# A change to a kernel

A Trainium2 kernel in raw Bass. Each change is traced through the code before it is run; then its result is given, and at the end why.

## The inputs

From the reference program:

~~~python
kernel_name = 'mk_metaformer_d1_conv_nhwc256_r2_977fab'
~~~

The reference program's inputs, by name, type and shape:

~~~text
x: float32 [4, 32, 32, 128]
L0_conv_w_offset: float32 [3, 3, 128, 27]
L0_conv_b_offset: float32 [27]
L0_conv_filt: float32 [128, 128, 3, 3]
L0_ffn_gate_w: float32 [128, 8]
L0_ffn_gate_b: float32 [8]
L0_ffn_W1: float32 [8, 128, 256]
L0_ffn_b1: float32 [8, 256]
L0_ffn_W2: float32 [8, 256, 128]
L0_ffn_b2: float32 [8, 128]
~~~

## The kernel

This version passes the check below. Parts that the changes do not touch are left out, as marked.

~~~python
from contextlib import ExitStack
import concourse.bass as bass
from concourse import mybir
F32 = mybir.dt.float32
BF16 = mybir.dt.bfloat16
I32 = mybir.dt.int32
U32 = mybir.dt.uint32
ALU = mybir.AluOpType
ACT = mybir.ActivationFunctionType
AX_X = mybir.AxisListType.X
P = 128
IMAGES, SIDE = 4, 32
C = 128
TAPS = 9
OFFS = 3 * TAPS
TILE = 4
TILES = SIDE // TILE
BANDS = IMAGES * SIDE // TILE
BPI = BANDS // IMAGES
REACH = 2
HALO = REACH + 1
WIN = TILE + 2 * HALO
# ... lines 23 to 25 left out
HATS = 2 * WIN
# ... lines 27 to 29 left out
TT = TILE * TILE
UNITS = [512, 512, 128]
GROUPS = [3, 3, 2]
EXPERTS, HID = 8, 256
# ... lines 34 to 49 left out
T_RANK, T_REGION, T_THRESH = 0, EXPERTS, 2 * EXPERTS
# ... lines 51 to 53 left out
T_COLS = T_BLKROW + BLOCKS
# ... lines 55 to 57 left out
SLOW_LINKS = 55
# ... lines 59 to 102 left out
def program(nc, x_rows, x_tiles, w_offset, b_offset, filt, gate_w, gate_b, experts,
            rel, spread, fold, base, ident, before, table, dest, padding, out):
    with ExitStack() as ctx:
        def sb(name, shape, dt=F32):
            return ctx.enter_context(nc.sbuf_tensor(name, shape, dt))
        def sem(name):
            return ctx.enter_context(nc.semaphore(name))
# ... lines 110 to 121 left out
        table_sb = sb("table_sb", [P, T_COLS])
# ... lines 123 to 128 left out
        gb_sb = sb("gb_sb", [P, EXPERTS])
# ... lines 130 to 137 left out
        x1 = sb("x1", [P, BANDS, C])
        xnT = sb("xnT", [C, 2, SIDE + 2, SIDE + 2])
        offs = sb("offs", [P, BANDS, OFFS])
        mask = sb("mask", [P, BANDS, TAPS, 2])
        top_all = sb("top_all", [P, BANDS, EXPERTS])
# ... lines 143 to 150 left out
        dist = sb("dist", [P, 2, TAPS * HATS])
        tent = sb("tent", [P, 2, TAPS * HATS])
        hat = sb("hat", [P, 2, TAPS * HATS])
# ... lines 154 to 159 left out
        samp = sb("samp", [C, 2, TAPS, P])
        st1 = sb("st1", [P, 2, 6])
        mv1 = sb("mv1", [P, 2, 2])
# ... lines 163 to 180 left out
        lg = sb("lg", [P, 2, EXPERTS])
        top = sb("top", [P, 2, EXPERTS])
        topi = sb("topi", [P, 2, EXPERTS], U32)
        chosen = sb("chosen", [P, 2, 2, EXPERTS])
        both = sb("both", [P, 2, EXPERTS], BF16)
        seen = sb("seen", [P, 2, EXPERTS], BF16)
        place = sb("place", [P, EXPERTS])
        placed = sb("placed", [P, 2, EXPERTS])
        slot_f = sb("slot_f", [P, 2])
        slot = sb("slot", [P, 2, 2], U32)
# ... lines 191 to 214 left out
        bank = [ctx.enter_context(nc.psum_tensor(f"bank{n}", [P, 512], F32)) for n in range(8)]
        bank4b = bank[4][:, :].bitcast(BF16)
        S_ = {}
        for name in (
            "settled tables_ready zeroed border_written x_in_0 x_in_1 x_in_2 x_in_3 x1_loaded experts_loaded early_loaded consts_loaded "
# ... lines 220 to 226 stand in the diff
            "rows_in_0 rows_in_1 rows_in_2 rows_in_3 w_in_0 w_in_1 w_in_2 w_in_3 rowsT_psum rowsT_ready h_psum h_ready y_psum2 to_ready y_done "
            "back_0 back_1 back_2 back_3 sent_0 sent_1 sent_2 sent_3 scaled res_step res_ready stored_0 stored_1 stored_2 stored_3"
        ).split():
            S_[name] = sem(name)
        s = type("Sems", (), S_)
# ... lines 232 to 240 stand in the diff
            return turn * RING + place, place % RING, turn + place // RING
        TURNS = BLOCKS // RING
        REST = BLOCKS - TURNS * RING
        def block_loop(eng, step):
            for place in range(RING):
                step(0, place)
            with eng.Fori(1, TURNS) as turn:
                for place in range(RING):
                    step(turn, place)
            for place in range(REST):
                step(TURNS, place)
        def previous(turn, place):
            return (turn - 1, RING - 1) if place == 0 else (turn, place - 1)
        def is_first(turn, place):
            return isinstance(turn, int) and turn * RING + place == 0
        def is_last(turn, place):
            return isinstance(turn, int) and turn * RING + place == BLOCKS - 1
# ... lines 258 to 265 left out
        def rows_of(ap, n):
            return ap.rearrange("(one o) -> one o", one=1).broadcast_to([P, n])
        def write_padding(eng, e, written):
            row = eng.value_load(pad_row[0:1, e:e + 1], min_val=e * REGION, max_val=e * REGION + P * BANDS)
            eng.dma_start(routed[bass.ds(row, BLOCK), :].rearrange("(j p) w -> p j w", p=P),
                          padding_sb[:, :, :].bitcast(F32)).then_inc(written, 16)
        def is_far(eng):
            eng.wait_ge(s.far_ready, 1)
            return eng.value_load(far[0:1, 0:1], min_val=0, max_val=1)
        def at_least(eng, semaphore, value):
            if not isinstance(value, int) or value > 0:
                eng.wait_ge(semaphore, value)
        @block.sync
        def _(sp):
# ... lines 280 to 317 left out
            def load_windows(b, par, image, row):
                at_least(sp, s.samp_psum, 3 * (b - 1))
                for t in range(TILES):
                    sp.dma_start(xwin[:, par, t, :], xpad[image, bass.ds(row, WIN), TILE * t:TILE * t + WIN, :]
                                 ).then_inc((s.win_even, s.win_odd)[par], 16)
            load_windows(0, 0, 0, 0)
            load_windows(1, 1, 0, TILE)
            sp.dma_start(x1[:, :, :], x_tiles.rearrange("b p c -> p b c")).then_inc(s.x1_loaded, 16)
# ... lines 326 to 375 left out
            sp.wait_ge(s.scat_even, 32 * (BANDS // 2))
            sp.wait_ge(s.scat_odd, 32 * (BANDS // 2))
# ... lines 378 to 401 left out
        def _(pool):
# ... lines 403 to 408 left out
            nc.gpsimd.memset(mask[:, :, :, :], 1.0).then_inc(s.zeroed, 1)
            nc.gpsimd.memset(hat3[:, :, TAPS, :], 0.0).then_inc(s.zeroed, 1)
            nc.gpsimd.memset(every_sb[:, :], 1.0).then_inc(s.zeroed, 1)
            nc.gpsimd.memset(seen[:, 0, :], 0.0).then_inc(s.zeroed, 1)
# ... lines 413 to 417 left out
            def distances(b, par):
# ... lines 419 to 421 left out
                nc.gpsimd.tensor_tensor(d, o.broadcast_to([P, TAPS, 2, WIN]), r, ALU.add
                                        ).then_inc(s.dist_ready, 1)
# ... lines 424 to 432 left out
            def pack(b, par):
                pool.wait_ge(s.xn2_ready, b + 1)
                settle(pool)
                at_least(pool, (s.scat_even, s.scat_odd)[par], (b // 2) * 32 if isinstance(b, int) else (b - par) * 16)
                if not isinstance(b, int):
                    settle(pool)
                nc.gpsimd.tensor_copy(payload[:, par, :, 0:C], xn2[:, par, :].unsqueeze(1).broadcast_to([P, 2, C])
                                      ).then_inc(s.payload_ready, 1)
                nc.gpsimd.tensor_copy(payload[:, par, :, C:C + 1].bitcast(I32), dest_sb[:, b, :].unsqueeze(2)
                                      ).then_inc(s.payload_ready, 1)
            def scatter(b, par):
                pool.wait_ge(s.slot_ready, b + 1)
                settle(pool)
                pool.wait_ge(s.payload_ready, b * 2 + 2)
                settle(pool)
                for c2 in range(2):
                    nc.gpsimd.indirect_dma_start(
                        routed, bass.IndirectOffsetOnAxis(slot[:, par, c2:c2 + 1], 0), payload[:, par, c2, :], None
                    ).then_inc((s.scat_even, s.scat_odd)[par], 16)
# ... lines 452 to 458 left out
            with pool.If(flag):
                def gather(b, par):
                    pool.wait_ge(s.idx_ready, b + 1)
                    settle(pool)
# ... lines 463 to 470 left out
                    gather(b, b)
                with pool.Fori(1, BANDS // 2) as i:
                    gather(i * 2, 0)
# ... lines 474 to 480 stand in the diff
                    if not known or b >= 3:
                        scatter(b - 3, 1 - par)
                    if not known or b >= 2:
# ... lines 484 to 496 stand in the diff
                pack(BANDS - 1, 1)
                scatter(BANDS - 1, 1)
# ... lines 499 to 501 left out
            def send(turn, place):
# ... lines 503 to 505 left out
                settle(pool)
# ... lines 507 to 511 left out
            with pool.Fori(0, TURNS) as turn:
# ... lines 513 to 517 left out
        def _(act):
# ... lines 519 to 530 left out
            def evacuate_xnT(m):
                at_least(act, s.conv_psum, (m - 1) * 2)
                for h in range(2):
                    act.wait_ge(s.xnT_psum, m * 2 + h + 1)
                    nc.scalar.activation(xnT[:, m % 2, 1 + 16 * h:17 + 16 * h, 1:1 + SIDE], image_view(bank[h][:, :]),
# ... lines 536 to 544 left out
            def mask_image(m):
                act.wait_ge(s.offs_ready, m + 1)
                bands = slice(m * BPI, (m + 1) * BPI)
                nc.scalar.activation(mask[:, bands, :, 1], offs[:, bands, 2 * TAPS:], ACT.Sigmoid).then_inc(s.mask_ready, 1)
# ... lines 549 to 561 left out
            def hi_part(b, par):
                act.wait_ge(s.hat_ready, b + 1)
# ... lines 564 to 571 left out
            def copy_y(b, par, u):
                act.wait_ge(s.y_psum, b * 3 + u + 1)
                at_least(act, s.S_ready, b * 3 + u - 1)
                slot, n = (par + u) % 2, UNITS[u]
                nc.scalar.activation(ysp[:, slot, 0:n], bank[slot][0:Q, 0:n], ACT.Copy).then_inc(s.y_ready, 1)
            def sample_view(par, g):
                t0 = sum(GROUPS[:g])
                return samp[:, par, :, :].rearrange("c k (t p) -> c t k p", t=TILES)[:, t0:t0 + GROUPS[g]]
            def evacuate_samples(b, par, g):
                at_least(act, s.e_psum, b - 1)
                act.wait_ge(s.samp_psum, b * 3 + g + 1)
                nc.scalar.activation(
                    sample_view(par, g),
                    bank[5 + (par + g) % 2][:, 0:GROUPS[g] * TAPS * TT].rearrange(
                        "c (t k p) -> c t k p", k=TAPS, p=TT), ACT.Copy).then_inc(s.samp_act, 1)
            def std_band(b, par):
                act.wait_ge(s.mean1_ready, b + 1)
                nc.scalar.activation(sd1[:, par:par + 1], mv1[:, par, 1:2], ACT.Sqrt,
                                     bias=eps_t[:, :]).then_inc(s.std1_ready, 1)
            def evacuate_tokens(b, par):
                act.wait_ge(s.t_psum, b + 1)
                nc.scalar.activation(xn2T[:, par, :], bank[4][:, 0:P], ACT.Copy).then_inc(s.xn2T_ready, 1)
# ... lines 594 to 599 left out
            with act.If(flag):
                with act.Fori(0, BANDS // 2) as i:
                    for par in range(2):
                        b = i * 2 + par
                        for k in range(TAPS):
                            act.wait_ge(s.g_psum, b * TAPS + k + 1)
                            nc.scalar.activation(samp[:, par, k, :], bank[k % 2][:, 0:P], ACT.Copy
                                                 ).then_inc(s.samp_slow, 1)
# ... lines 608 to 635 stand in the diff
            act.wait_ge(s.pad_ready, 1)
            for e in range(SP_PADS, EXPERTS - POOL_PADS):
                write_padding(act, e, s.pads_written)
            def evacuate_rows(turn, place):
                i, slot, uses = block_at(turn, place)
                act.wait_ge(s.rowsT_psum, i + 1)
                at_least(act, s.h_psum, i - (RING - 1))
                nc.scalar.activation(rowsT[:, slot, :], bank[slot][:, 0:BLOCK], ACT.Copy).then_inc(s.rowsT_ready, 1)
            def gelu(turn, place):
                i, slot, uses = block_at(turn, place)
                act.wait_ge(s.h_psum, i + 1)
                at_least(act, s.y_psum2, i - (RING - 1))
                for h in range(HALVES):
                    nc.scalar.activation(hid[:, slot, h, :], bank[RING + slot][:, h * BLOCK:(h + 1) * BLOCK], ACT.Gelu,
# ... lines 650 to 667 left out
        def _(dve):
            def stats_image(m):
                dve.wait_ge(x_arrived[m], 16)
                bands = range(m * BPI, (m + 1) * BPI)
                for b in bands:
                    last = nc.vector.bn_stats(st8[:, b, :], x_nat[:, b, :])
                last.then_inc(s.dve_stat8, 1)
                dve.wait_ge(s.dve_stat8, m + 1)
                for b in bands:
                    nc.vector.bn_aggr(mv8[:, b, :], st8[:, b, :]).then_inc(s.stats8, 1)
            def normalise_image(m):
# ... lines 679 to 682 left out
                for b in bands:
                    last = nc.vector.tensor_scalar(x_nat[:, b, :], x_nat[:, b, :], mv8[:, b, 0:1],
                                                   rs8[:, b:b + 1], ALU.subtract, ALU.mult)
                last.then_inc(s.xn_ready, 1)
            def offsets_image(m):
                dve.wait_ge(s.fold_psum, m * 2 + 2)
                bands = slice(m * BPI, (m + 1) * BPI)
                nc.vector.tensor_tensor(
                    offs[:, bands, :], bank[5][:, 0:BPI * OFFS].rearrange("p (b o) -> p b o", o=OFFS),
                    boff_sb[:, :].unsqueeze(1).broadcast_to([P, BPI, OFFS]), ALU.add).then_inc(s.offs_ready, 1)
# ... lines 693 to 696 left out
                nc.vector.tensor_tensor(within.rearrange("p (b o) -> p b o", b=BPI), o, o, ALU.mult
                                        ).then_inc(s.near_ready, 1)
                dve.wait_ge(s.near_ready, 3 * m + 1)
                nc.vector.tensor_scalar(within, within, float(REACH * REACH), None, ALU.is_le
# ... lines 701 to 719 stand in the diff
                dve.wait_ge(s.x_psum, b * 3 + u + 1)
# ... lines 721 to 743 stand in the diff
                dve.wait_ge(s.dve_rstd, b + 1)
                at_least(dve, s.t_psum, b - 1)
                at_least(dve, s.payload_ready, 2 * (b - 1))
# ... lines 747 to 791 stand in the diff
            dve.wait_ge(s.early_loaded, 16 * 4)
            for m in range(IMAGES - 1):
# ... lines 794 to 801 stand in the diff
                                    ALU.is_lt).then_inc(s.far_ready, 1)
            dve.wait_ge(s.mask_ready, IMAGES)
            dve.wait_ge(s.consts_loaded, 16 * N_CONSTS)
            dve.wait_ge(s.x1_loaded, 16)
            flag = is_far(dve)
            with dve.If(flag):
                def gathered_band(b, par):
                    n = [0]
                    def link(ins, total=SLOW_LINKS):
# ... lines 811 to 814 left out
                    link(nc.vector.tensor_tensor(pos[:, :], offs[:, b, 0:2 * TAPS], base_sb[:, 0:2 * TAPS], ALU.add))
                    link(nc.vector.tensor_scalar(pos[:, :], pos[:, :], 1.0, float(PADDED - 2), ALU.max, ALU.min))
                    link(nc.vector.tensor_copy(posi[:, :], pos[:, :]))
                    link(nc.vector.tensor_copy(posf[:, :], posi[:, :]))
                    link(nc.vector.tensor_tensor(over[:, :], posf[:, :], pos[:, :], ALU.is_gt))
                    link(nc.vector.tensor_tensor(low[:, :], posf[:, :], over[:, :], ALU.subtract))
                    fr1 = frac[:, :, 1, :]
                    link(nc.vector.tensor_tensor(fr1, pos[:, :].rearrange("p (a k) -> p a k", a=2),
                                                 low[:, :].rearrange("p (a k) -> p a k", a=2), ALU.subtract))
                    link(nc.vector.tensor_scalar(frac[:, :, 0, :], fr1, -1.0, 1.0, ALU.mult, ALU.add))
                    link(nc.vector.scalar_tensor_tensor(line[:, :], low[:, 0:TAPS], float(PADDED),
                                                        low[:, TAPS:2 * TAPS], ALU.mult, ALU.add))
                    for c4 in range(4):
                        link(nc.vector.tensor_scalar(cell[:, c4, :], line[:, :], base_sb[:, 2 * TAPS:2 * TAPS + 1],
                                                     float((c4 // 2) * PADDED + c4 % 2), ALU.add, ALU.add))
                    nc.vector.tensor_copy(idx[:, :, :], cell[:, :, :]).then_inc(s.idx_ready, 1)
                    for a in range(2):
                        link(nc.vector.tensor_tensor(wx[:, a, :], frac[:, 1, a, :], mask[:, b, :, 1], ALU.mult))
                    for c4 in range(4):
                        link(nc.vector.tensor_tensor(cw[:, c4, :], frac[:, 0, c4 // 2, :], wx[:, c4 % 2, :], ALU.mult))
                    dve.wait_ge(s.gathered, b * (16 * 4 * TAPS) + 16 * 4 * TAPS)
                    for k in range(TAPS):
                        link(nc.vector.tensor_scalar(gsum[:, k, :], corner[:, 0, k, :], cw[:, 0, k:k + 1], None,
                                                     ALU.mult))
                    for c4 in range(1, 4):
                        for k in range(TAPS):
                            link(nc.vector.scalar_tensor_tensor(gsum[:, k, :], corner[:, c4, k, :],
                                                                cw[:, c4, k:k + 1], gsum[:, k, :],
                                                                ALU.mult, ALU.add))
# ... lines 844 to 854 stand in the diff
                with dve.Fori(1, BANDS // 2) as i:
# ... lines 856 to 894 stand in the diff
                m[0] += 1
                dve.wait_ge(s.plan_step, m[0])
            def row_of(first, n):
                return table_sb[0:1, first:first + n]
            n_thr = P * BANDS // BLOCK
            dve.wait_ge(s.count_psum, 1)
            then(nc.vector.tensor_copy(count[:, :], bank[6][0:1, 0:EXPERTS]))
            nc.vector.tensor_tensor(pad_row[:, :], count[:, :], row_of(T_REGION, EXPERTS), ALU.add
                                    ).then_inc(s.pad_ready, 1)
            then(nc.vector.tensor_tensor(over_t[:, :, :], count[:, :].unsqueeze(2).broadcast_to([1, EXPERTS, n_thr]),
                                         row_of(T_THRESH, n_thr).unsqueeze(1).broadcast_to([1, EXPERTS, n_thr]),
                                         ALU.is_gt))
            then(nc.vector.tensor_reduce(nblk[:, :], over_t[:, :, :], AX_X, ALU.add))
            then(nc.vector.tensor_tensor(tri_t[:, :, :], nblk[:, :].unsqueeze(1).broadcast_to([1, EXPERTS, EXPERTS]),
                                         row_of(T_TRI, EXPERTS * EXPERTS).rearrange("o (a b) -> o a b", a=EXPERTS),
                                         ALU.mult))
            then(nc.vector.tensor_reduce(upto[:, :], tri_t[:, :, :], AX_X, ALU.add))
            then(nc.vector.tensor_tensor(past[:, :, :], row_of(T_BLK, BLOCKS).unsqueeze(2).broadcast_to([1, BLOCKS, EXPERTS]),
                                         upto[:, :].unsqueeze(1).broadcast_to([1, BLOCKS, EXPERTS]), ALU.is_ge))
            then(nc.vector.tensor_reduce(blk_e[:, :], past[:, :, :], AX_X, ALU.add))
            then(nc.vector.tensor_tensor(past_n[:, :, :], past[:, :, :],
                                         nblk[:, :].unsqueeze(1).broadcast_to([1, BLOCKS, EXPERTS]), ALU.mult))
            then(nc.vector.tensor_reduce(blk_first[:, :], past_n[:, :, :], AX_X, ALU.add))
            then(nc.vector.scalar_tensor_tensor(blk_row[:, :], blk_first[:, :], -float(BLOCK), row_of(T_BLKROW, BLOCKS),
                                                ALU.mult, ALU.add))
            then(nc.vector.scalar_tensor_tensor(blk_row[:, :], blk_e[:, :], float(REGION), blk_row[:, :],
                                                ALU.mult, ALU.add))
            nc.vector.tensor_scalar(blk_i[:, :], blk_row[:, :], float(IDLE_ROW), None, ALU.min
                                    ).then_inc(s.plan_ready, 1)
            dve.wait_ge(s.stashed, BANDS)
            nc.vector.tensor_tensor(e_all[:, :, :], top_all[:, :, :],
                                    top_all[:, :, 0:1].broadcast_to([P, BANDS, EXPERTS]), ALU.subtract
                                    ).then_inc(s.exp_in, 1)
            dve.wait_ge(s.exp_out, 1)
            nc.vector.tensor_reduce(e_sum[:, :], e_all[:, :, :], AX_X, ALU.add).then_inc(s.share_step, 1)
# ... lines 930 to 932 left out
            nc.vector.tensor_tensor(share[:, 1, :], e_all[:, :, 1], share[:, 0, :], ALU.mult).then_inc(s.share_step, 1)
# ... lines 934 to 943 left out
            def finish(turn, place):
# ... lines 945 to 948 left out
                nc.vector.tensor_tensor(y[:, slot, :, :], bank[slot][:, BLOCK:2 * BLOCK].rearrange(
                    "p (j c) -> p j c", c=C), b2_row, ALU.add).then_inc(s.y_done, 1)
# ... lines 951 to 957 left out
            for g in range(BANDS // GB):
# ... lines 959 to 961 left out
                for j in range(GB):
                    b = g * GB + j
                    nc.vector.scalar_tensor_tensor(res[:, group_slot, j, :], y_back[:, group_slot, 0, j, :], share[:, 0, b:b + 1],
                                                   x1[:, b, :], ALU.mult, ALU.add).then_inc(s.res_step, 1)
# ... lines 966 to 970 left out
        def _(pe):
# ... lines 972 to 991 left out
            def fold_groups(m, h):
# ... lines 993 to 995 left out
                for b in range(4):
                    c0 = (4 * h + b) * OFFS
                    last = nc.tensor.matmul(bank[5][:, c0:c0 + OFFS], conv_sb[:, h, b * P:(b + 1) * P], fold_sb[:, :],
# ... lines 999 to 1011 left out
            for m in range(IMAGES):
                last = nc.tensor.matmul(bank[6][0:1, 0:1], near_n[:, m:m + 1], ones[:, :],
                                        start=(m == 0), stop=(m == IMAGES - 1))
            last.then_inc(s.near_psum, 1)
            def transpose_hats(b, par):
                pe.wait_ge(s.hat3_ready, b + 1)
                if not isinstance(b, int) or b >= 3:
                    pe.wait_ge(s.route, (b - 3) * 6 + 1)
# ... lines 1020 to 1024 left out
            def spread_hats(b, par, u):
# ... lines 1026 to 1028 left out
                at_least(pe, s.y_ready, b * 3 + u - 1)
                nc.tensor.matmul(bank[slot][0:Q, 0:n], spread_sb[:, 2 * odd, :], moving,
                                 start=True, stop=True).then_inc(s.y_psum, 1)
                at_least(pe, s.S_ready, b * 3 + u - 1)
                nc.tensor.matmul(bank[2 + slot][0:Q, 0:n], spread_sb[:, 2 * odd + 1, :], moving,
                                 start=True, stop=True).then_inc(s.x_psum, 1)
            ORDER = [0, 2, 4, 6, 1, 3, 5, 7, 8]
            def sample(b, par, loads, g):
# ... lines 1037 to 1047 stand in the diff
                    last = nc.tensor.matmul(bank[5 + (par + g) % 2][:, i * TAPS * TT:(i + 1) * TAPS * TT],
                                            xwin[:, par, t, :], weights[:, t], start=True, stop=True)
                last.then_inc(s.samp_psum, 1)
            FIRST_TAPS = 6
            def project(b, par, taps, order):
                if taps[0] == 0:
                    at_least(pe, s.x1_ready, b)
                    at_least(pe, s.place_ready, b - 1)
                for j in taps:
                    last = nc.tensor.matmul(bank[7][:, 0:C], samp[:, par, j, :], filt_sb[:, order[j], :],
                                            start=(j == 0), stop=(j == TAPS - 1))
# ... lines 1059 to 1066 stand in the diff
            def gate(b, par):
                pe.wait_ge(s.xn2T_ready, b + 1)
                nc.tensor.matmul(bank[4][:, 0:EXPERTS], xn2T[:, par, :], gw_sb[:, :],
                                 start=True, stop=True).then_inc(s.l_psum, 1)
            def count_places(b, par):
                pe.wait_ge(s.route, b * 6 + 5)
                where = bank[7][:, 256:256 + EXPERTS]
                nc.tensor.matmul(where, before_sb[:, :], both[:, par, :], start=True, stop=False)
                nc.tensor.matmul(where, every_sb[:, :], seen[:, par, :], start=False, stop=True
                                 ).then_inc(s.place_psum, 1)
# ... lines 1077 to 1080 left out
            with pe.If(flag):
                pe.wait_ge(s.win_even, 16 * TILES)
                pe.wait_ge(s.win_odd, 16 * TILES)
                with pe.Fori(0, BANDS // 2) as i:
                    for par in range(2):
                        b = i * 2 + par
                        pe.wait_ge(s.gsum_ready, b + 1)
                        for k in range(TAPS):
                            if k >= 2:
                                pe.wait_ge(s.samp_slow, b * TAPS + k - 1)
                            nc.tensor.transpose(bank[k % 2][:, 0:P], gsum[:, k, :], ident_sb[:, :]
                                                ).then_inc(s.g_psum, 1)
                        pe.wait_ge(s.samp_slow, b * TAPS + TAPS)
                        for j in range(TAPS):
                            last = nc.tensor.matmul(bank[7][:, 0:C], samp[:, par, j, :], filt_sb[:, j, :],
                                                    start=(j == 0), stop=(j == TAPS - 1))
                        last.then_inc(s.e_psum, 1)
                        transpose_tokens(b, par)
                        gate(b, par)
                        count_places(b, par)
            with pe.Else():
# ... lines 1102 to 1107 stand in the diff
                    if not known or b >= 1:
                        samples_ready(b - 1)
                        project(b - 1, 1 - par, range(FIRST_TAPS), ORDER)
                    if not known or b >= 2:
                        gate(b - 2, par)
                    spread_hats(b, par, 2)
                    if not known or b >= 1:
                        project(b - 1, 1 - par, range(FIRST_TAPS, TAPS), ORDER)
                    sample(b, par, loads, 0)
                    if not known or b + 1 < BANDS:
# ... lines 1118 to 1144 stand in the diff
            def transpose_rows(turn, place):
                i, slot, uses = block_at(turn, place)
                pe.wait_ge(rows_arrived[slot], uses * 16 + 16)
                at_least(pe, s.y_done, i - (RING - 1))
                for j in range(SUBS):
                    last = nc.tensor.transpose(bank[slot][:, j * P:(j + 1) * P], rows_in[:, slot, j, 0:C], ident_sb[:, :])
                last.then_inc(s.rowsT_psum, 1)
            def up(turn, place):
# ... lines 1153 to 1155 left out
                at_least(pe, s.h_ready, (i - (RING - 1)) * HALVES)
                for h in range(HALVES):
                    last = nc.tensor.matmul(bank[RING + slot][:, h * BLOCK:(h + 1) * BLOCK],
                                            w_blk[:, slot, h * P:(h + 1) * P], rowsT[:, slot, :], start=True, stop=True)
                last.then_inc(s.h_psum, 1)
            def down(turn, place):
                i, slot, uses = block_at(turn, place)
                pe.wait_ge(s.h_ready, i * HALVES + HALVES)
                for j in range(SUBS):
                    for h in range(HALVES):
                        last = nc.tensor.matmul(bank[slot][:, BLOCK + j * C:BLOCK + (j + 1) * C],
# ... lines 1167 to 1214 left out
~~~

## The check

Each version is built for the chip and then run in the instruction-level simulator with its race detector on. The run must end, and the outputs must be finite and agree with the reference within bounds. A version can fail by a data race, a semaphore race, a deadlock, NaN or inf, wrong values, a read of memory that it has not written, or a refusal by the build. The simulator fills memory that was never written with NaN and refuses most reads of bytes that still belong to an earlier tile.

## Change 1, to the kernel above

~~~diff
--- before.py
+++ after.py
@@ -220,7 +220,7 @@
             "stats8 std8 rstd8 xn_ready xn_stored_first xn_stored_rest xnT_psum xnT_ready conv_psum conv_ready fold_psum "
             "offs_ready mask_ready near_ready near_psum far_ready dve_stat8 dve_hat dve_stat dve_rstd dve_slow "
             "pool_step dist_ready hat_ready hi_ready hat3_ready hatT_psum hatT_ready y_psum x_psum y_ready S_ready "
-            "win_even win_odd samp_psum samp_act samp_dve e_psum x1_ready std1_ready mean1_ready xn2_ready "
+            "win_even win_odd samp_psum samp_act e_psum x1_ready std1_ready mean1_ready xn2_ready "
             "t_psum xn2T_ready l_psum base_free base_loaded idx_ready gathered gsum_ready g_psum samp_slow "
             "route stashed place_psum place_ready placed_ready slot_f_ready slot_ready payload_ready scat_even scat_odd "
             "exp_in exp_out warmed share_step count_psum plan_step pad_ready plan_ready idle_written pads_written pads_by_pool "
@@ -232,9 +232,17 @@
         block = ctx.enter_context(nc.Block())
         def image_view(bank_ap):
             return bank_ap.rearrange("c (r w) -> c r w", w=SIDE)
-        HEAD = 4
-        PAIRS_OF_BANDS = (BANDS - HEAD - 3) // 2
-        TAIL = HEAD + 2 * PAIRS_OF_BANDS
+        HEAD, STRIDE = 4, 4
+        STRIDES = (BANDS - HEAD - 3) // STRIDE
+        TAIL = HEAD + STRIDE * STRIDES
+        def band_loop(eng, step):
+            for b in range(HEAD):
+                step(b, b % 2, b // 2 + 1)
+            with eng.Fori(0, STRIDES) as i:
+                for place in range(STRIDE):
+                    step(i * STRIDE + (HEAD + place), place % 2, i * 2 + ((HEAD + place) // 2 + 1))
+            for b in range(TAIL, BANDS):
+                step(b, b % 2, b // 2 + 1)
         def settle(eng):
             eng.sem_inc(s.settled, 1)
         def block_at(turn, place):
@@ -474,7 +482,7 @@
                     gather(i * 2 + 1, 1)
             with pool.Else():
                 distances(2, 0)
-                def step(b, par):
+                def step(b, par, _):
                     known = isinstance(b, int)
                     if not known or b + 2 < BANDS:
                         split(b + 2, par)
@@ -484,13 +492,7 @@
                         pack(b - 2, par)
                     if not known or b + 3 < BANDS:
                         distances(b + 3, 1 - par)
-                for b in range(HEAD):
-                    step(b, b % 2)
-                with pool.Fori(0, PAIRS_OF_BANDS) as i:
-                    step(i * 2 + HEAD, 0)
-                    step(i * 2 + HEAD + 1, 1)
-                for b in range(TAIL, BANDS):
-                    step(b, b % 2)
+                band_loop(pool, step)
                 scatter(BANDS - 3, 1)
                 pack(BANDS - 2, 0)
                 scatter(BANDS - 2, 0)
@@ -608,28 +610,23 @@
                         std_band(b, par)
                         evacuate_tokens(b, par)
             with act.Else():
-                def step(b, par):
+                def step(b, par, _):
                     known = isinstance(b, int)
                     copy_y(b, par, 0)
                     copy_y(b, par, 1)
                     if not known or b >= 2:
                         evacuate_tokens(b - 2, par)
                     copy_y(b, par, 2)
+                    evacuate_samples(b, par, 0)
                     if not known or b + 2 < BANDS:
                         hi_part(b + 2, par)
-                    evacuate_samples(b, par, 0)
-                    if not known or b >= 1:
-                        std_band(b - 1, 1 - par)
                     if not known or b + 1 < BANDS:
                         evacuate_hatT(b + 1)
                     evacuate_samples(b, par, 1)
-                for b in range(HEAD):
-                    step(b, b % 2)
-                with act.Fori(0, PAIRS_OF_BANDS) as i:
-                    step(i * 2 + HEAD, 0)
-                    step(i * 2 + HEAD + 1, 1)
-                for b in range(TAIL, BANDS):
-                    step(b, b % 2)
+                    if not known or b >= 1:
+                        std_band(b - 1, 1 - par)
+                    evacuate_samples(b, par, 2)
+                band_loop(act, step)
                 evacuate_tokens(BANDS - 2, 0)
                 std_band(BANDS - 1, 1)
                 evacuate_tokens(BANDS - 1, 1)
@@ -701,19 +698,22 @@
                                         ).then_inc(s.near_ready, 1)
                 dve.wait_ge(s.near_ready, 3 * m + 2)
                 nc.vector.tensor_reduce(near_n[:, m:m + 1], within, AX_X, ALU.add).then_inc(s.near_ready, 1)
-            def hats(b, par):
-                dve.wait_ge(s.dist_ready, b + 1)
-                nc.vector.scalar_tensor_tensor(tent[:, par, :], dist[:, par, :], -1.0, dist[:, par, :],
-                                               ALU.mult, ALU.max).then_inc(s.dve_hat, 1)
-                dve.wait_ge(s.dve_hat, b * 2 + 1)
-                nc.vector.tensor_scalar(tent[:, par, :], tent[:, par, :], -1.0, 0.0, ALU.add, ALU.min
-                                        ).then_inc(s.dve_hat, 1)
-                dve.wait_ge(s.dve_hat, b * 2 + 2)
-                nc.vector.tensor_tensor(
-                    hat[:, par, :].rearrange("p (k j) -> p k j", j=WIN),
-                    tent[:, par, :].rearrange("p (k j) -> p k j", j=WIN),
-                    mask[:, b, :, :].rearrange("p k yx -> p (k yx)").unsqueeze(2).broadcast_to([P, 2 * TAPS, WIN]),
-                    ALU.mult).then_inc(s.hat_ready, 1)
+            def hats(b, par, link):
+                if link == 0:
+                    dve.wait_ge(s.dist_ready, b + 1)
+                    nc.vector.scalar_tensor_tensor(tent[:, par, :], dist[:, par, :], -1.0, dist[:, par, :],
+                                                   ALU.mult, ALU.max).then_inc(s.dve_hat, 1)
+                elif link == 1:
+                    dve.wait_ge(s.dve_hat, b * 2 + 1)
+                    nc.vector.tensor_scalar(tent[:, par, :], tent[:, par, :], -1.0, 0.0, ALU.add, ALU.min
+                                            ).then_inc(s.dve_hat, 1)
+                else:
+                    dve.wait_ge(s.dve_hat, b * 2 + 2)
+                    nc.vector.tensor_tensor(
+                        hat[:, par, :].rearrange("p (k j) -> p k j", j=WIN),
+                        tent[:, par, :].rearrange("p (k j) -> p k j", j=WIN),
+                        mask[:, b, :, :].rearrange("p k yx -> p (k yx)").unsqueeze(2).broadcast_to([P, 2 * TAPS, WIN]),
+                        ALU.mult).then_inc(s.hat_ready, 1)
             def multiply(b, par, u):
                 at_least(dve, s.samp_psum, (b - 1) * 3)
                 dve.wait_ge(s.y_ready, b * 3 + u + 1)
@@ -721,23 +721,18 @@
                 slot, n, c0 = (par + u) % 2, UNITS[u], sum(UNITS[:u])
                 nc.vector.tensor_tensor(S[:, par, c0:c0 + n], ysp[:, slot, 0:n], bank[2 + slot][0:Q, 0:n],
                                         ALU.mult).then_inc(s.S_ready, 1)
-            def samples(b, par):
-                at_least(dve, s.e_psum, b - 1)
-                dve.wait_ge(s.samp_psum, b * 3 + 3)
-                t0 = sum(GROUPS[:2])
-                nc.vector.tensor_copy(
-                    samp[:, par, :, :].rearrange("c k (t p) -> c t k p", t=TILES)[:, t0:],
-                    bank[5 + par][:, 0:GROUPS[2] * TAPS * TT].rearrange("c (t k p) -> c t k p", k=TAPS, p=TT)
-                ).then_inc(s.samp_dve, 1)
-            def residual(b, par):
-                dve.wait_ge(s.e_psum, b + 1)
-                nc.vector.tensor_tensor(x1[:, b, :], x1[:, b, :], bank[7][:, 0:C], ALU.add).then_inc(s.x1_ready, 1)
-                dve.wait_ge(s.x1_ready, b + 1)
-                settle(dve)
-                nc.vector.bn_stats(st1[:, par, :], x1[:, b, :]).then_inc(s.dve_stat, 1)
-                dve.wait_ge(s.dve_stat, b + 1)
-                settle(dve)
-                nc.vector.bn_aggr(mv1[:, par, :], st1[:, par, :]).then_inc(s.mean1_ready, 1)
+            def residual(b, par, link):
+                if link == 0:
+                    dve.wait_ge(s.e_psum, b + 1)
+                    nc.vector.tensor_tensor(x1[:, b, :], x1[:, b, :], bank[7][:, 0:C], ALU.add).then_inc(s.x1_ready, 1)
+                elif link == 1:
+                    dve.wait_ge(s.x1_ready, b + 1)
+                    settle(dve)
+                    nc.vector.bn_stats(st1[:, par, :], x1[:, b, :]).then_inc(s.dve_stat, 1)
+                else:
+                    dve.wait_ge(s.dve_stat, b + 1)
+                    settle(dve)
+                    nc.vector.bn_aggr(mv1[:, par, :], st1[:, par, :]).then_inc(s.mean1_ready, 1)
             def normalise(b, par):
                 dve.wait_ge(s.std1_ready, b + 1)
                 nc.vector.reciprocal(rs1[:, par:par + 1], sd1[:, par:par + 1]).then_inc(s.dve_rstd, 1)
@@ -747,45 +742,56 @@
                 nc.vector.tensor_scalar(xn2[:, par, :], x1[:, b, :], mv1[:, par, 0:1], rs1[:, par:par + 1],
                                         ALU.subtract, ALU.mult).then_inc(s.xn2_ready, 1)
             CHAIN = 6
-            def add_gate_bias(b, par):
-                dve.wait_ge(s.l_psum, b + 1)
-                nc.vector.tensor_tensor(lg[:, par, :], bank[4][:, 0:EXPERTS], gb_sb[:, :], ALU.add
-                                        ).then_inc(s.route, 1)
-            def choose(b, par):
-                dve.wait_ge(s.route, b * CHAIN + 1)
-                settle(dve)
-                nc.vector.max(top[:, par, :], lg[:, par, :]).then_inc(s.route, 1)
-                dve.wait_ge(s.route, b * CHAIN + 2)
-                settle(dve)
-                nc.vector.max_index(topi[:, par, :], top[:, par, :], lg[:, par, :]).then_inc(s.route, 1)
-                nc.vector.tensor_copy(top_all[:, b, :], top[:, par, :]).then_inc(s.stashed, 1)
-                dve.wait_ge(s.route, b * CHAIN + 3)
-                nc.vector.tensor_tensor(
-                    chosen[:, par, :, :], table_sb[:, T_RANK:T_RANK + EXPERTS].unsqueeze(1).broadcast_to([P, 2, EXPERTS]),
-                    topi[:, par, 0:2].unsqueeze(2).broadcast_to([P, 2, EXPERTS]), ALU.is_equal).then_inc(s.route, 1)
-                dve.wait_ge(s.route, b * CHAIN + 4)
-                nc.vector.tensor_tensor(both[:, par, :], chosen[:, par, 0, :], chosen[:, par, 1, :], ALU.add
-                                        ).then_inc(s.route, 1)
-                dve.wait_ge(s.route, b * CHAIN + 5)
-                at_least(dve, s.place_psum, b)
-                nc.vector.tensor_tensor(seen[:, 1 - par, :], seen[:, par, :], both[:, par, :], ALU.add
-                                        ).then_inc(s.route, 1)
-            def place_rows(b, par):
-                dve.wait_ge(s.place_psum, b + 1)
-                nc.vector.tensor_tensor(place[:, :], bank[7][:, 256:256 + EXPERTS],
-                                        table_sb[:, T_REGION:T_REGION + EXPERTS], ALU.add).then_inc(s.place_ready, 1)
-                dve.wait_ge(s.place_ready, b + 1)
-                nc.vector.tensor_tensor(placed[:, :, :], chosen[:, par, :, :],
-                                        place[:, :].unsqueeze(1).broadcast_to([P, 2, EXPERTS]), ALU.mult
-                                        ).then_inc(s.placed_ready, 1)
-                dve.wait_ge(s.placed_ready, b + 1)
-                at_least(dve, s.slot_ready, b)
-                if not isinstance(b, int) or b >= 2:
-                    dve.wait_ge((s.scat_even, s.scat_odd)[par],
-                                (b // 2) * 32 if isinstance(b, int) else (b - par) * 16)
-                nc.vector.tensor_reduce(slot_f[:, :], placed[:, :, :], AX_X, ALU.add).then_inc(s.slot_f_ready, 1)
-                dve.wait_ge(s.slot_f_ready, b + 1)
-                nc.vector.tensor_copy(slot[:, par, :], slot_f[:, :]).then_inc(s.slot_ready, 1)
+            def choose(b, par, link):
+                if link == 0:
+                    dve.wait_ge(s.l_psum, b + 1)
+                    nc.vector.tensor_tensor(lg[:, par, :], bank[4][:, 0:EXPERTS], gb_sb[:, :], ALU.add
+                                            ).then_inc(s.route, 1)
+                    return
+                dve.wait_ge(s.route, b * CHAIN + link)
+                if link == 1:
+                    settle(dve)
+                    nc.vector.max(top[:, par, :], lg[:, par, :]).then_inc(s.route, 1)
+                elif link == 2:
+                    settle(dve)
+                    nc.vector.max_index(topi[:, par, :], top[:, par, :], lg[:, par, :]).then_inc(s.route, 1)
+                    nc.vector.tensor_copy(top_all[:, b, :], top[:, par, :]).then_inc(s.stashed, 1)
+                elif link == 3:
+                    nc.vector.tensor_tensor(
+                        chosen[:, par, :, :],
+                        table_sb[:, T_RANK:T_RANK + EXPERTS].unsqueeze(1).broadcast_to([P, 2, EXPERTS]),
+                        topi[:, par, 0:2].unsqueeze(2).broadcast_to([P, 2, EXPERTS]), ALU.is_equal
+                    ).then_inc(s.route, 1)
+                elif link == 4:
+                    nc.vector.tensor_tensor(both[:, par, :], chosen[:, par, 0, :], chosen[:, par, 1, :], ALU.add
+                                            ).then_inc(s.route, 1)
+                else:
+                    at_least(dve, s.place_psum, b)
+                    nc.vector.tensor_tensor(seen[:, 1 - par, :], seen[:, par, :], both[:, par, :], ALU.add
+                                            ).then_inc(s.route, 1)
+            def place_rows(b, par, link):
+                if link == 0:
+                    dve.wait_ge(s.place_psum, b + 1)
+                    nc.vector.tensor_tensor(place[:, :], bank[7][:, 256:256 + EXPERTS],
+                                            table_sb[:, T_REGION:T_REGION + EXPERTS], ALU.add).then_inc(s.place_ready, 1)
+                elif link == 1:
+                    dve.wait_ge(s.place_ready, b + 1)
+                    nc.vector.tensor_tensor(placed[:, :, :], chosen[:, par, :, :],
+                                            place[:, :].unsqueeze(1).broadcast_to([P, 2, EXPERTS]), ALU.mult
+                                            ).then_inc(s.placed_ready, 1)
+                elif link == 2:
+                    dve.wait_ge(s.placed_ready, b + 1)
+                    at_least(dve, s.slot_ready, b)
+                    nc.vector.tensor_reduce(slot_f[:, :], placed[:, :, :], AX_X, ALU.add).then_inc(s.slot_f_ready, 1)
+                else:
+                    dve.wait_ge(s.slot_f_ready, b + 1)
+                    if not isinstance(b, int) or b >= 2:
+                        dve.wait_ge((s.scat_even, s.scat_odd)[par],
+                                    (b // 2) * 32 if isinstance(b, int) else (b - par) * 16)
+                    nc.vector.tensor_copy(slot[:, par, :], slot_f[:, :]).then_inc(s.slot_ready, 1)
+            def run(chain, b, par, links):
+                for link in links:
+                    chain(b, par, link)
             for m in range(IMAGES):
                 stats_image(m)
                 normalise_image(m)
@@ -794,8 +800,9 @@
                 offsets_image(m)
             dve.wait_ge(s.mask_ready, 1)
             dve.wait_ge(s.zeroed, N_CLEARED)
-            hats(0, 0)
-            hats(1, 1)
+            for b in range(2):
+                for link in range(3):
+                    hats(b, b, link)
             offsets_image(IMAGES - 1)
             dve.wait_ge(s.near_psum, 1)
             nc.vector.tensor_scalar(far[:, :], bank[6][0:1, 0:1], float(P * BANDS * 2 * TAPS), None,
@@ -844,11 +851,10 @@
                     assert n[0] == SLOW_LINKS
                     nc.vector.tensor_copy(over[:, 0:1], gsum[:, 0, 0:1]).then_inc(s.gsum_ready, 1)
                     dve.sem_inc(s.base_free, 1)
-                    residual(b, par)
+                    run(residual, b, par, range(3))
                     normalise(b, par)
-                    add_gate_bias(b, par)
-                    choose(b, par)
-                    place_rows(b, par)
+                    run(choose, b, par, range(CHAIN))
+                    run(place_rows, b, par, range(4))
                 dve.sem_inc(s.base_free, 1)
                 for b in range(2):
                     gathered_band(b, b)
@@ -856,39 +862,43 @@
                     gathered_band(i * 2, 0)
                     gathered_band(i * 2 + 1, 1)
             with dve.Else():
-                def step(b, par):
+                def step(b, par, _):
                     known = isinstance(b, int)
+                    placing = (lambda link: place_rows(b - 3, 1 - par, link)) if not known or b >= 3 else (lambda link: None)
+                    choosing = (lambda link: choose(b - 2, par, link)) if not known or b >= 2 else (lambda link: None)
+                    adding = (lambda link: residual(b - 1, 1 - par, link)) if not known or b >= 1 else (lambda link: None)
+                    hatting = (lambda link: hats(b + 2, par, link)) if not known or b + 2 < BANDS else (lambda link: None)
+                    placing(0)
                     multiply(b, par, 0)
+                    placing(1)
                     multiply(b, par, 1)
-                    if not known or b >= 2:
-                        add_gate_bias(b - 2, par)
+                    placing(2)
+                    choosing(0)
+                    placing(3)
                     multiply(b, par, 2)
-                    if not known or b + 2 < BANDS:
-                        hats(b + 2, par)
-                    if not known or b >= 1:
-                        residual(b - 1, 1 - par)
-                    if not known or b >= 2:
-                        choose(b - 2, par)
+                    hatting(0)
+                    choosing(1)
+                    hatting(1)
+                    adding(0)
+                    choosing(2)
+                    hatting(2)
+                    adding(1)
+                    choosing(3)
+                    adding(2)
+                    choosing(4)
+                    choosing(5)
                     if not known or b >= 1:
                         normalise(b - 1, 1 - par)
-                    samples(b, par)
-                    if not known or b >= 2:
-                        place_rows(b - 2, par)
-                for b in range(HEAD):
-                    step(b, b % 2)
-                with dve.Fori(0, PAIRS_OF_BANDS) as i:
-                    step(i * 2 + HEAD, 0)
-                    step(i * 2 + HEAD + 1, 1)
-                for b in range(TAIL, BANDS):
-                    step(b, b % 2)
-                residual(BANDS - 1, 1)
-                add_gate_bias(BANDS - 2, 0)
-                choose(BANDS - 2, 0)
-                normalise(BANDS - 1, 1)
-                place_rows(BANDS - 2, 0)
-                add_gate_bias(BANDS - 1, 1)
-                choose(BANDS - 1, 1)
-                place_rows(BANDS - 1, 1)
+                band_loop(dve, step)
+                b = BANDS - 1
+                run(residual, b, 1, range(3))
+                choose(b - 1, 0, 0)
+                normalise(b, 1)
+                run(choose, b - 1, 0, range(1, CHAIN))
+                run(place_rows, b - 2, 1, range(4))
+                run(choose, b, 1, range(CHAIN))
+                run(place_rows, b - 1, 0, range(4))
+                run(place_rows, b, 1, range(4))
             m = [0]
             def then(ins):
                 ins.then_inc(s.plan_step, 1)
@@ -1037,11 +1047,7 @@
                 if g == 0:
                     pe.wait_ge(s.S_ready, b * 3 + 3)
                     pe.wait_ge((s.win_even, s.win_odd)[par], loads * (16 * TILES))
-                    at_least(pe, s.samp_act, b * 2)
-                elif g == 1:
-                    at_least(pe, s.samp_dve, b)
-                else:
-                    pe.wait_ge(s.samp_act, b * 2 + 1)
+                at_least(pe, s.samp_act, b * 3 + g - 1)
                 weights = S[:, par, :].rearrange("q (k t p) -> q t k p", k=TAPS, t=TILES)
                 for i in range(GROUPS[g]):
                     t = sum(GROUPS[:g]) + i
@@ -1059,8 +1065,7 @@
                 if taps[-1] == TAPS - 1:
                     last.then_inc(s.e_psum, 1)
             def samples_ready(b):
-                pe.wait_ge(s.samp_act, b * 2 + 2)
-                pe.wait_ge(s.samp_dve, b + 1)
+                pe.wait_ge(s.samp_act, b * 3 + 3)
             def transpose_tokens(b, par):
                 pe.wait_ge(s.xn2_ready, b + 1)
                 nc.tensor.transpose(bank[4][:, 0:P], xn2[:, par, :], ident_sb[:, :]).then_inc(s.t_psum, 1)
@@ -1102,6 +1107,8 @@
                 def step(b, par, loads):
                     known = isinstance(b, int)
                     spread_hats(b, par, 0)
+                    if not known or b >= 3:
+                        count_places(b - 3, 1 - par)
                     spread_hats(b, par, 1)
                     if not known or b >= 2:
                         transpose_tokens(b - 2, par)
@@ -1118,27 +1125,22 @@
                         transpose_hats(b + 1, 1 - par)
                     sample(b, par, loads, 1)
                     sample(b, par, loads, 2)
-                    if not known or b >= 2:
-                        pe.wait_ge(s.x1_ready, b)
-                        count_places(b - 2, par)
-                for b in range(HEAD):
-                    step(b, b % 2, b // 2 + 1)
-                with pe.Fori(0, PAIRS_OF_BANDS) as i:
-                    step(i * 2 + HEAD, 0, i + 3)
-                    step(i * 2 + HEAD + 1, 1, i + 3)
-                for b in range(TAIL, BANDS):
-                    step(b, b % 2, b // 2 + 1)
-                samples_ready(BANDS - 1)
-                project(BANDS - 1, 1, range(TAPS), ORDER)
-                transpose_tokens(BANDS - 2, 0)
-                gate(BANDS - 2, 0)
-                pe.wait_ge(s.x1_ready, BANDS)
-                count_places(BANDS - 2, 0)
-                pe.wait_ge(s.route, (BANDS - 2) * 6 + 1)
-                transpose_tokens(BANDS - 1, 1)
-                gate(BANDS - 1, 1)
-                pe.wait_ge(s.place_ready, BANDS - 1)
-                count_places(BANDS - 1, 1)
+                band_loop(pe, step)
+                b = BANDS - 1
+                pe.wait_ge(s.route, (b - 2) * 6 + 1)
+                transpose_tokens(b - 1, 0)
+                samples_ready(b)
+                project(b, 1, range(TAPS), ORDER)
+                gate(b - 1, 0)
+                pe.wait_ge(s.x1_ready, b + 1)
+                count_places(b - 2, 1)
+                pe.wait_ge(s.route, (b - 1) * 6 + 1)
+                transpose_tokens(b, 1)
+                gate(b, 1)
+                pe.wait_ge(s.place_ready, b - 1)
+                count_places(b - 1, 0)
+                pe.wait_ge(s.place_ready, b)
+                count_places(b, 1)
             pe.wait_ge(s.route, BANDS * 6)
             nc.tensor.matmul(bank[6][:, 0:EXPERTS], every_sb[:, :], seen[:, 0, :], start=True, stop=True
                              ).then_inc(s.count_psum, 1)
~~~

### Trace

1. The diff in order.
   - Names: `samp_dve` goes.
   - Loops: `band_loop` has head 4, stride 4, `STRIDES` = (32-4-3)//4 = 6 and `TAIL` = 28.
   - Pool: only the loop driver changes.
   - ACT: `evacuate_samples(b, par, 2)` is added, and `hi_part` and `std_band` move.
   - DVE: `hats`, `residual`, `choose` and `place_rows` are cut into links. `samples` goes. `place_rows` moves from band b-2 to band b-3. The `scat_*` wait moves from the reduce to the `slot` copy. The tail is rewritten.
   - PE: the `samp_act` waits become b*3+g-1. `samples_ready` waits for b*3+3. `count_places(b - 3, 1 - par)` follows `spread_hats(b, par, 0)`. The tail is rewritten.
   - Far branch: the same chains go through `run`.

2. Loop coverage. The head gives 0..3, the dynamic part gives 4 + 4i + place for i = 0..5, hence 4..27, and the tail gives 28..31. The parity is place%2, since 4 and 4i are even. The window count for b=4 is 0+3 = 3, equal to b//2+1. For place 2 it is i*2+4, and b=6 gives 4. The largest dynamic b is 27, and b+3 = 30 is below 32. Coverage is complete.

3. Do banks 5 and 6 rotate safely with one evacuating engine? Chunk n = 3b+g uses bank 5+(b+g)%2, and 3b+g has the parity of b+g, so banks alternate. `at_least(pe, s.samp_act, b * 3 + g - 1)` asks for n-1 evacuations, so chunk n-2 has left the bank. For b=0 the values are -1, 0 and 1, and the first two are skipped correctly. `samples_ready(b)` asks for all three of band b. Reuse of `samp` is held by `at_least(act, s.e_psum, b - 1)`. This closes.

4. Does the new ACT order stall? In step b, `hi_part(b+2)` needs `hatting(2)`. DVE reaches that after `adding(0)`, which needs `e_psum` b from `project(b-1)`. PE runs that projection before `sample(b, par, loads, 0)`, and it needs only `samp_act` 3b from the previous ACT step. Chunk 0 is evacuated before `hi_part`. `std_band(b-1)` needs `adding(2)`, which waits on nothing later in ACT's step. `sample(b, ., 2)` needs chunk 0 only. No cycle appears here.

5. `count_places(b-3)` against DVE reads of bank 7. Can PE write columns 256.. while DVE reads 0:C in `residual(b-2)`? `count_places(b-3)` waits for `route` (b-3)*6+5, which is `choosing(4)` of DVE step b-1. In that step `adding(0)` is `residual(b-2)`, and `adding(1)` waits on its `x1_ready` before `choosing(4)`. The read is complete, so the dropped in-loop `x1_ready` wait is covered. For b=3, `route` >= 5 comes in step 2 after `x1_ready` reached 2.

6. Accumulation bits in bank 7. By the Trainium skill's PSUM page, a starting matmul clears the bits of the bank over its quadrants, so a count between the two parts of a projection would break the sum. The count comes after `spread_hats(b, par, 0)`, while both parts of `project(b-1)` come later in the same step. They do not interleave.

7. `project` and the read of `place`. `project(B)` with `taps[0] == 0` runs `at_least(pe, s.place_ready, b - 1)`, hence B-1. In step b, B is b-1, so the wait is for b-2. `place_rows(b-3)` link 0 brings `place_ready` to exactly b-2. It needs `place_psum` b-2 from `count_places(b-3)`, issued earlier in the same PE step. At b=3 the value is 1, from band 0. At b=16 it is 14, from band 13. At b=31 `project(30)` needs 29, from band 28. All are met.

8. Buffers shared by the links. `seen[:, 1 - par, :]` of `choose(B)` waits for `place_psum` B, so `count_places(B-1)` has read it. `both[:, par]` is rewritten after `placing(0)` of the same step confirmed the older count. `chosen` for b-3 and b-2 has opposite parity. `slot_f` is guarded by `slot_ready` b. The moved `scat_*` wait stands directly before the `slot` write that it protects. These close.

9. The PE tail, with b = 31. Its order is: wait `route` >= 29*6+1 = 175, `transpose_tokens(30)`, `samples_ready(31)`, `project(31, 1, range(TAPS), ORDER)`, `gate(30)`, wait `x1_ready` 32, `count_places(29)`. Route 175 belongs to `choosing(0)` of band 29, done in DVE step 31. `xn2_ready` 31 comes from `normalise(30)` in step 31. Both are met.

10. Is the wait inside `project(31)` also met? `range(TAPS)` begins with 0, so PE waits for `x1_ready` >= 31, which is met by `residual(30)`, and for `place_ready` >= 30. DVE steps up to 31 run `place_rows` for bands 0..28, giving 29 increments. The thirtieth is `place_rows(29)` link 0.

11. Where is `place_rows(29)`? In the DVE tail it is `run(place_rows, b - 2, 1, range(4))`, behind `run(residual, b, 1, range(3))`. Link 0 of that residual waits for `e_psum` >= 32, the increment of `project(31)` itself. `place_rows(29)` also waits for `place_psum` >= 30, incremented by `count_places(29)`, which PE issues after `project(31)`.

12. The cycle closes twice: PE at `place_ready` 30 waits for DVE, and DVE at `e_psum` 32 waits for PE. Even without the DVE order, PE's own `count_places(29)` stands behind the blocked wait. No other printed line increments `place_ready` in the near branch. In the old order `place_rows(b-2)` ran in step 31 and supplied the thirtieth increment, so the unchanged wait was satisfied there.

13. Branches. The far branch runs each band's count before the next projection, so it does not meet this. Which branch the inputs take depends on left-out lines. The near `Else` branch carries all the restructured pipeline and is the expected one.

14. Weighing. Bank rotation, bank 7 ordering and the slot buffers hold in the steady state. The fault is certain on every schedule of the near branch: the last projection requires a placement whose count is issued after it. The forecast is a deadlock after band 31's step, with PE waiting for `place_ready` 30 while it stands at 29.

Verdict before the run: it deadlocks (chance of passing: 4 in 100).

### Result

The version deadlocked.

~~~text
DeadlockException: Deadlock detected!
simulate(): machine quiescent with 43 timeline(s) still parked — deadlock:
  core 0 I-2089: parked on SemWait { wait: SyncWait { sync_type: semaphore, id: 169, ant_name: Some("slot_ready"), wait_mode: sem_ge_imm, wait_value: Some(30), wait_reg: None }, receive_overhead_ns: 8 }
  core 0 I-2802: parked on SemWait { wait: SyncWait { sync_type: semaphore, id: 151, ant_name: Some("mean1_ready"), wait_mode: sem_ge_imm, wait_value: Some(32), wait_reg: None }, receive_overhead_ns: 8 }
  core 0 I-4935: parked on SemWait { wait: SyncWait { sync_type: semaphore, id: 148, ant_name: Some("e_psum"), wait_mode: sem_ge_imm, wait_value: Some(32), wait_reg: None }, receive_overhead_ns: 7 }
  core 0 I-595: parked on SemWait { wait: SyncWait { sync_type: semaphore, id: 179, ant_name: Some("pad_ready"), wait_mode: sem_ge_imm, wait_value: Some(1), wait_reg: None }, receive_overhead_ns: 0 }
  core 0 I-6241: parked on SemWait { wait: SyncWait { sync_type: semaphore, id: 166, ant_name: Some("place_ready"), wait_mode: sem_ge_imm, wait_value: Some(30), wait_reg: None }, receive_overhead_ns: 29 }
[cut]
~~~

## Trying a fix

Steps 10 to 12 found this fault: PE is parked on `place_ready` 30 inside `project(31)`, DVE on `e_psum` 32 in `residual(31)`. Pool's `slot_ready` 30, ACT's `mean1_ready` 32 and the `pad_ready` 1 wait follow from it. The list of 43 timelines is cut.

~~~diff
--- before.py
+++ after.py
@@ -892,9 +892,9 @@
                 band_loop(dve, step)
                 b = BANDS - 1
+                run(place_rows, b - 2, 1, range(4))
                 run(residual, b, 1, range(3))
                 choose(b - 1, 0, 0)
                 normalise(b, 1)
                 run(choose, b - 1, 0, range(1, CHAIN))
-                run(place_rows, b - 2, 1, range(4))
                 run(choose, b, 1, range(CHAIN))
                 run(place_rows, b - 1, 0, range(4))
@@ -1130,9 +1130,9 @@
                 pe.wait_ge(s.route, (b - 2) * 6 + 1)
                 transpose_tokens(b - 1, 0)
+                count_places(b - 2, 1)
                 samples_ready(b)
                 project(b, 1, range(TAPS), ORDER)
                 gate(b - 1, 0)
                 pe.wait_ge(s.x1_ready, b + 1)
-                count_places(b - 2, 1)
                 pe.wait_ge(s.route, (b - 1) * 6 + 1)
                 transpose_tokens(b, 1)
~~~

`count_places(29)` needs `route` 179, which DVE reaches in step 31 after `residual(30)` has read bank 7, and `project(30)` already waited for `place_ready` 29. `place_rows(29)` then supplies 30 before `residual(31)`. Its `scat_odd` 448 comes from bands through 27. The later counts keep their `place_ready` waits, and `x1_ready` 32 still precedes `count_places(30)`. The remaining risk is a race that the deadlock hid, in left-out lines or the reordered steady state. Chance of passing: 86 in 100.

The patched version passed the check.

The pass confirms that `count_places(29)` before `project(31)`, with `place_rows(29)` before `residual(31)`, breaks the cycle; the patched version was not run on a chip. The patch cures the fault and keeps the links, the stride and the later placing. It puts band 29's count and the first link of its placement before band 31's projection, which the kept wait for `place_ready` 30 requires anyway. The other three links stand before `residual(31)` on DVE and may still run beside that projection. No run tested either move alone.

## Why change 1 failed

The rule comes from the code: each engine takes its waits in order, so a wait on a count hangs when an increment that it needs stands behind it, directly or through another engine's wait. Before the change `place_rows(b - 2, par)` ran inside step 31, ahead of the DVE tail, and kept the same wait in `project` met. A chip would hang as well, since the cycle lies in the kernel's own semaphores; not run there.

The trace in hindsight. The trace's forecast was right, by the real cause. Steps 10 and 11 decided it, and the message bears them out.

Step 4 is false where it says the projection "needs only `samp_act` 3b": `project(b-1)` also waits for `x1_ready` b-1 and `place_ready` b-2. Step 7 checks the second correctly, so nothing followed from it.

Step 13 rested on left-out lines in calling the near branch "the expected one"; the near-branch waits in the message settle that. Step 5 closes by `route`; the patched version adds no `x1_ready` wait inside the loop and passed, which agrees with it.

To carry over. When a pipeline stage is moved one band later, recount every unchanged wait on that stage's semaphore, the epilogue included, and check that neither the supplier nor its own producer stands behind the waiting call or behind anything that waits for that call.
